# A change to a kernel

A Trainium2 kernel in Tile. Each change is traced through the code before it is run; then its result is given, and at the end why.

## The inputs

From the reference program:

~~~python
kernel_name = 'mk_conv_preact_d2_conv_nhwc96_29db72'
~~~

The reference program's inputs, by name, type and shape:

~~~text
x: float32 [1, 64, 64, 96]
L0_conv_in_proj_w: float32 [96, 384]
L0_conv_conv_w: float32 [192, 1, 3, 3]
L0_conv_conv_b: float32 [192]
L0_conv_x_proj_w: float32 [192, 38]
L0_conv_dt_proj_w: float32 [6, 192]
L0_conv_dt_proj_b: float32 [192]
L0_conv_A_log: float32 [192, 16]
L0_conv_D_skip: float32 [192]
L0_conv_out_proj_w: float32 [192, 96]
L0_conv_ln_g: float32 [192]
L0_conv_ln_b: float32 [192]
L1_conv_W_in: float32 [384, 96]
L1_conv_conv_w: float32 [192, 3]
L1_conv_conv_b: float32 [192]
L1_conv_W_x: float32 [38, 192]
L1_conv_W_dt: float32 [192, 6]
L1_conv_b_dt: float32 [192]
L1_conv_A_log: float32 [192, 16]
L1_conv_D: float32 [192]
L1_conv_W_out: float32 [96, 192]
~~~

## The kernel

This version passes the check below. Parts that the changes do not touch are left out, as marked.

~~~python
import itertools
from contextlib import ExitStack
import numpy as np
import concourse.bass as bass
import concourse.tile as tile
from concourse import mybir
from concourse._compat import with_exitstack
from concourse.masks import make_identity
F32 = mybir.dt.float32
BF16 = mybir.dt.bfloat16
AF = mybir.ActivationFunctionType
ALU = mybir.AluOpType
PSUM = bass.MemoryType.PSUM
DRAM = bass.MemoryType.DRAM
H = W = 64
L = H * W
C = 96
DI = 192
NS = 16
R = 6
E = R + 2 * NS
P = 128
HALF = DI - P
GRP = 3
NB = 512
NCH = L // NB
CH = 1024
NSC = L // CH
GN_EPS = 1e-5
LN_EPS = 1e-5
UNITS = ([(n,) for n in range(NS)], [(n, n + NS // 2) for n in range(NS // 2)])
A_COL = (0, NS)
UNIT = len(UNITS[0]) + len(UNITS[1])
CW = CH + NB
B_ROWS, DT_ROW, C_ROW = 96, 96, 96 + R
ROWS = C_ROW + NS
CB, DTB, DSK, LNG, LNB, ALOG = 0, 2, 4, 6, 8, 10
NVEC = ALOG + NS + NS // 2
# ... lines 39 to 41 left out
    at = (nodes + 1) / 2
# ... lines 43 to 49 left out
DIRS = 4
WT = 192
WIN = WCLASS[0][2]
# ... lines 53 to 56 left out
    at = (nodes + 1) / 2
# ... lines 58 to 64 left out
LOG1P_S, LOG1P_Q = _log1p_quadratics()
# ... lines 66 to 68 left out
    found, at = [], 0
# ... lines 70 to 75 left out
    part, (step, n) = ap.ap
    return bass.AP(ap.tensor, ap.offset + (n - 1) * step, [list(part), [-step, n]])
def group_norm_scale(nc, sb, ps, grp, stats, name):
    mv = sb.tile([C, 2], F32, name=f"mv_{name}")
    nc.vector.bn_aggr(mv, stats)
    mean, dev, rstd = (sb.tile([C, 1], F32, name=f"{x}_{name}") for x in ("mean", "dev", "rstd"))
    p0 = ps.tile([C, 1], F32, tag="gn", name=f"gn0_{name}")
    nc.tensor.matmul(p0, grp, mv[:, 0:1], start=True, stop=True)
    nc.vector.tensor_scalar(mean, p0, 1.0 / GRP, None, ALU.mult)
    nc.vector.tensor_sub(dev, mv[:, 0:1], mean)
    nc.vector.scalar_tensor_tensor(dev, dev, dev, mv[:, 1:2], ALU.mult, ALU.add)
    p1 = ps.tile([C, 1], F32, tag="gn", name=f"gn1_{name}")
    nc.tensor.matmul(p1, grp, dev, start=True, stop=True)
    nc.vector.tensor_scalar(rstd, p1, 1.0 / GRP, GN_EPS, ALU.mult, ALU.add)
    nc.scalar.activation(rstd, rstd, AF.Sqrt)
    nc.vector.reciprocal(rstd, rstd)
    return mean, rstd
# ... lines 93 to 98 left out
    lay = {}
    lay["w_z"] = sb.tile([C, 2, P], F32, name=f"wz_{name}")
    nc.sync.dma_start(lay["w_z"], w_z)
    lay["dt_w"] = sb.tile([R, 2, P], F32, name=f"dtw_{name}")
    nc.sync.dma_start(lay["dt_w"], dt_w)
    for key, src, n in (("w_x", w_x, E), ("w_out", w_out, C)):
        lay[key] = [
            sb.tile([P, n], F32, name=f"{key}0_{name}"),
            sb.tile([HALF, n], F32, name=f"{key}1_{name}"),
        ]
# ... lines 109 to 112 left out
    lay = {}
    lay["vec"] = sb.tile([P, NVEC], F32, name="vec_1")
    nc.sync.dma_start(lay["vec"], vec)
    lay["A"] = minus_exp(nc, sb, lay["vec"], "1")
    lay["w_z"] = sb.tile([C, 2, P], F32, name="wz_1")
    nc.sync.dma_start(lay["w_z"], w_z)
    lay["dt_w"] = sb.tile([DT_ROW + R, 2, P], F32, name="dtw_1")
# ... lines 120 to 124 left out
        for to, src in ((raw, w_x), (w_o, w_out)):
# ... lines 126 to 132 left out
        for copy in range(3):
# ... lines 134 to 145 left out
    cw = sb.tile([C, taps, 2 * P], F32, name=f"cw_{name}")
# ... lines 147 to 153 left out
        col = bass.ts(c, NB)
        for t in range(2):
            pc = ps.tile([P, NB], F32, tag="conv", bufs=3, name=f"pc_{name}_{c}_{t}")
# ... lines 157 to 164 left out
        pd = ps.tile([E, NB], F32, tag="dbl", bufs=2, name=f"pd_{name}_{c}")
# ... lines 166 to 168 left out
    bias = lay["vec"][:, DTB + t : DTB + t + 1]
# ... lines 170 to 176 left out
            pv = ps.tile([P, NB], F32, tag="pv", name=f"pv_{name}_{c}")
            nc.tensor.matmul(pv, lay["dt_w"][:, t, :], low, start=True, stop=True)
# ... lines 179 to 188 left out
    share = P // len(states)
# ... lines 190 to 197 left out
        b, cc, da = [], [], []
        for c in range(NSC):
            b.append(pools["B"].tile([P, CH], F32, tag="B", name=f"B_{tag}_{c}"))
            load_states(nc, b[c], dbl_dram, R, states, c)
            cc.append(pools["C"].tile([P, CH], F32, tag="C", name=f"C_{tag}_{c}"))
            load_states(nc, cc[c], dbl_dram, R + NS, states, c)
            da.append(pools["dA"].tile([P, CH], F32, tag="dA", name=f"dA_{tag}_{c}"))
# ... lines 205 to 251 left out
        stats = sb.tile([C, NCH, nc.vector.BN_STATS_DIM], F32, name=f"stats0{name}")
# ... lines 253 to 255 left out
                nc.tensor.transpose(pt[:, bass.ts(j, P)], xt[:, c * (NB // P) + j, :], k["ident"])
# ... lines 257 to 260 left out
        rows = NB // W
# ... lines 262 to 273 left out
    cw = sb.tile([C, taps, 2 * P], F32, name=f"cw_{name}")
# ... lines 275 to 282 left out
    def __init__(self, of, tc, last=None):
        self.of, self.tc, self.engine, self.last = of, tc, last is not None, last or {}
# ... lines 285 to 304 left out
class Layer0:
    def __init__(self, nc, tc, k, lay, x, w_in, conv_w, w_out, x1, stats, dram, flag):
        self.raw, self.tc, self.nc = nc, tc, Ordered(nc, tc)
        self.k, self.lay, self.x, self.x1, self.stats = k, lay, x, x1, stats
        self.w_in, self.conv_w, self.w_out, self.dram, self.flag = w_in, conv_w, w_out, dram, flag
# ... lines 310 to 316 left out
        rows = self.x.rearrange("(p c) d -> p c d", c=n)
# ... lines 318 to 324 left out
        self.cw = sb.tile([C, 9, 2 * P], F32, name="cw_0")
# ... lines 326 to 331 left out
        self.taps = sb.tile([P, 9], F32, name="taps_0")
# ... lines 333 to 336 left out
        for hf in range(2):
            nc.sync.dma_start(self.w_o[self.half(hf), 1, 0:C], self.w_out[P:DI])
    def front(self, sb, ps):
        nc, k, x1 = self.nc, self.k, self.x1
        n = L // P
        stats = sb.tile([C, NCH, nc.vector.BN_STATS_DIM], F32, name="stats0")
# ... lines 343 to 345 left out
                nc.tensor.transpose(pt[:, j, :], self.xt[:, b * (NB // P) + j, :], k["ident"])
# ... lines 347 to 351 left out
        mean, rstd = group_norm_scale(nc, sb, ps, k["grp"], stats, "0")
        shift = sb.tile([C, 1], F32, name="shift0")
# ... lines 354 to 361 left out
        rows = NB // W
# ... lines 363 to 370 left out
        nc, lay, side = self.nc, self.lay, WT // H
        n = (side + 2) * (W + 2)
        work = sb.tile([P, 2 * CW], F32, tag="wg_0", name="window_work")
        xw, acc = work[:, 0 : 4 * n], work[:, 4 * n : 4 * n + DIRS * WT]
        for cols in range(2):
# ... lines 376 to 411 left out
        for cols in range(2):
            pw = ps.tile([P, 2, side, H], F32, tag="conv", bufs=3, name=f"pw_{cols}")
# ... lines 414 to 431 left out
        for cols in range(2):
# ... lines 433 to 438 left out
        for back in range(2):
# ... lines 440 to 445 left out
        nc, rows, side = self.nc, NB // W, WT // H
        made = []
        def evict():
            to, of = made.pop(0)
            nc.scalar.activation(to, of, AF.Identity, bias=self.lay["vec"][:, CB : CB + 1])
            self.convolved += 1
        for c in range(NCH):
            lo, hi = side if c == 0 else 0, rows - side if c == NCH - 1 else rows
            pc = ps.tile([P, NB], F32, tag="conv", bufs=3, name=f"pc_{c}")
# ... lines 455 to 471 left out
        nc, rows = self.nc, NB // W
        n = (rows + 2) // 2 * (W + 2)
        def project(c):
            px = ps.tile([P, 2, NB], F32, tag="px", name=f"px_{c}")
            for i in range(2):
                for hf in range(2):
                    at = ((2 * c + hf) * rows + i * (rows + 2) // 2) * (W + 2)
                    nc.tensor.matmul(
                        px[self.half(hf), i, 0:n], self.wi[:, P : P + HALF],
                        free(self.pad, (1, n), at=at), start=True, stop=True,
                    )
            xz = sb.tile([P, rows + 2, W + 2], F32, tag="xz", bufs=2, name=f"xz_{c}")
            nc.scalar.copy(free(xz, (n, 2), (1, n)), free(px, (NB, 2), (1, n)))
            return xz
# ... lines 486 to 514 left out
        nc, d4, rows = self.nc, self.k["d4"], WT
# ... lines 516 to 525 left out
        nc, k, lay, uw = self.nc, self.k, self.lay, self.uw
# ... lines 527 to 541 left out
        e, dt, acc, cum = ([None, None] for _ in range(4))
        for t in range(2):
            pv = ps.tile([P, 2, NB], F32, tag="pv", name=f"pvw_{t}")
# ... lines 545 to 567 left out
        def load(key, t):
            flat[key, t] = sb.tile(
                [P, n_cols[t]], F32, name=f"w{key}_{t}"
            )
            share = P // (1 + t)
            for i in range(1 + t):
                nc.sync.dma_start(
                    flat[key, t][i * share : (i + 1) * share, :],
                    rows_dram["BC".index(key), i : i + 1, 0 : n_cols[t]].to_broadcast(
                        [share, n_cols[t]]
                    ),
                )
# ... lines 580 to 586 left out
        last = list(e)
        for i, (_, b) in enumerate(LOG1P_Q):
# ... lines 589 to 605 left out
        da, g = (
            [sb.tile([P, (2 * CW, n_cols[1])[t]], F32, name=f"w{n}_{t}") for t in range(2)]
            for n in ("da", "g")
        )
# ... lines 610 to 644 left out
            nc.vector.tensor_mul(gate, gate, flat["B", t])
# ... lines 646 to 650 left out
            nc.vector.tensor_mul(gate, h, flat["C", t])
# ... lines 652 to 671 left out
        y1 = ps.tile([P, 2, NB], F32, tag="pv", name="wy_1")
# ... lines 673 to 688 left out
        self.z_tiles = [sb.tile([P, 2 * CW], F32, tag=f"w{n}_0", name=f"sz_{n}") for n in ("da", "g")]
    def check(self, sb, ps):
        nc, k, lay = self.nc, self.k, self.lay
# ... lines 692 to 706 left out
        pf = ps.tile([1, P], F32, tag="rows", name="pflag")
        nc.tensor.transpose(pf, worst[1], k["ident"])
# ... lines 709 to 726 left out
    def add_window1(self, y):
        for d in range(DIRS):
# ... lines 729 to 736 left out
            for hf in range(2):
# ... lines 738 to 741 left out
                src = free(
# ... lines 743 to 746 left out
    def sz(self, c):
        return self.z_tiles[c // 2][:, c % 2 * CW : (c % 2 + 1) * CW]
    def project_z(self, c, ps):
        nc, rows, w_z = self.nc, NB // W, self.lay["w_z"]
        for part in range(3):
            pz = ps.tile([P, NB], F32, tag="conv", bufs=3, name=f"pz0_{c}_{part}")
            for hf in (part,) if part < 2 else range(2):
                at = (2 * c + hf) * rows
                xn = self.pad[:, 1 + at : 1 + at + rows, 1 : W + 1]
# ... lines 756 to 762 left out
    def mean_rows(self, tiles, name):
        nc, mones = self.nc, self.k["mones"][0]
        rows = self.rows.tile([P, NB], F32, tag="rows", name=name)
        for t in range(2):
            for b in range(4):
                hf = b % 2
                part, col = (slice(0, P), hf * NB) if t == 0 else (self.half(hf), CH)
# ... lines 770 to 774 left out
    def spread(self, rows, c, name):
        nc, sel = self.nc, self.sel
        bc = self.bc.tile([P, 3, NB], F32, tag="bc", name=name)
        for t in range(2):
            for hf in range(2):
                to, m = (bc[:, hf, :], P) if t == 0 else (bc[self.half(hf), 2, :], HALF)
# ... lines 781 to 784 left out
    def tile(self, shape, name, c, bufs=2):
        return self.sb.tile(shape, F32, tag=name, bufs=bufs, name=f"{name}0_{c}")
    def out(self, c):
        for hf in range(2):
            self.out_half(c, hf)
    def out_half(self, c, hf):
        nc, v = self.nc, self.v[:, c, :]
        cols = slice(c * CH + hf * NB, c * CH + (hf + 1) * NB)
        po = self.po.tile([P, NB], F32, tag="po", name=f"po0_{c}_{hf}")
# ... lines 794 to 796 left out
        half = self.half(hf)
# ... lines 798 to 805 left out
    def deviation(self, pair):
        rows = self.mean_rows([self.sq[2 * pair], self.sq[2 * pair + 1]], f"pq_{pair}")
        self.rstd[pair] = dev = self.tile([P, NB], "dev", pair)
        self.nc.scalar.activation(dev, rows, AF.Sqrt, bias=self.k["ln_eps"])
    def inverse(self, pair):
        self.nc.vector.reciprocal(self.rstd[pair], self.rstd[pair])
    def scale(self, c):
        nc, vec = self.nc, self.lay["vec"]
        bc = self.spread(self.rstd[c // 2], c, f"br_{c}")
        parts = slice(0, CH), slice(CH, CW)
        for t, col in enumerate(parts):
# ... lines 817 to 820 left out
        for t, col in enumerate(parts):
# ... lines 822 to 825 left out
    def norm_and_out(self):
        self.mean, self.sq, self.rstd = {}, {}, {}
        for pair in range(2):
            rows = self.mean_rows([self.v[:, 2 * pair + i, :] for i in range(2)], f"pm_{pair}")
            self.mean[pair] = self.tile([P, NB], "mean", pair)
            self.nc.scalar.copy(self.mean[pair], rows)
        for step, at in (
            (self.center, 0), (self.center, 1), (self.center, 2), (self.deviation, 0),
            (self.center, 3), (self.inverse, 0), (self.scale, 0), (self.scale, 1),
            (self.deviation, 1), (self.inverse, 1), (self.out, 0), (self.scale, 2), (self.out, 1),
            (self.scale, 3), (self.out, 2),
        ):
# ... lines 838 to 840 left out
    def run(self, load):
        nc, tc, side = self.nc, self.tc, WT // H
        with ExitStack() as st:
# ... lines 844 to 847 left out
            cw = ExitStack()
            win = st.enter_context(tc.tile_pool(name="win", bufs=1))
# ... lines 850 to 855 left out
            ) as ps:
                load = load(nc)
# ... lines 858 to 879 left out
            work = self.windows(win, ps)
# ... lines 881 to 887 left out
            pools = [
# ... lines 889 to 896 left out
def layer0_general(nc, tc, k, lay, x, w_in, conv_w, u, xT_dram, dram, keep):
    dbl_rows = dram.tile([E, L], F32, name="dbl_rows")
    dbl_cols = dram.tile([E, L], F32, name="dbl_cols")
    with tc.tile_pool(name="a", bufs=1) as sb, tc.tile_pool(name="ap", bufs=1, space=PSUM) as ps:
        pad, norm = layer0_front(nc, tc, sb, keep, k, x, xT_dram, "g")
        rows = NB // W
        dbl = sb.tile([E, L], F32, name="dbl0")
        conv_in(
            nc, lay, u, sb, ps, w_in, conv_w, 9,
            lambda c, k: pad[:, c * rows + k // 3 : (c + 1) * rows + k // 3, k % 3 : k % 3 + W],
            dbl, "0",
        )
        nc.sync.dma_start(dbl_rows, dbl)
        dblc = sb.tile([E, L], F32, name="dblc")
        nc.vector.tensor_copy(
            dblc.rearrange("p (w h) -> p w h", h=H), dbl.rearrange("p (h w) -> p w h", w=W)
        )
        nc.scalar.dma_start(dbl_cols, dblc)
    for t in range(2):
        with tc.tile_pool(name=f"seq{t}", bufs=5) as seq:
            def seq_tile(name):
                return seq.tile([P, L], F32, tag="seq", name=f"{name}_{t}")
            def cumulate(dt, name):
                cf, cb = seq_tile(f"cf{name}"), seq_tile(f"cb{name}")
                one = k["ones"][:, 0:1].to_broadcast([P, L])
                nc.vector.tensor_tensor_scan(cf, one, dt, 0.0, ALU.mult, ALU.add)
                nc.vector.tensor_tensor_scan(
                    reverse(cb), one, reverse(dt), 0.0, ALU.mult, ALU.add
# ... lines 925 to 931 left out
            with ExitStack() as st:
                pools = {
                    k: st.enter_context(tc.tile_pool(name=f"{k}_{t}", bufs=n))
                    for k, n in (("B", 4), ("C", 4), ("dA", 4), ("g", 1), ("h", 2))
# ... lines 936 to 938 left out
                scan_tile(nc, lay, t, dt, w, gates, dbl_rows, k["fold"], k["gate_bias"], y, pools, f"r{t}")
                dtc, wc = seq_tile("dtc"), seq_tile("wc")
                for to, of in ((dtc, dt), (wc, w)):
                    nc.scalar.copy(
                        to.rearrange("p (w h) -> p w h", h=H), of.rearrange("p (h w) -> p w h", w=W)
                    )
                for c in range(NCH):
                    col = bass.ts(c, NB)
                    nc.vector.scalar_tensor_tensor(
                        u[:, t, col], u[:, t, col], k["d4"][:, t : t + 1], y[:, col], ALU.mult, ALU.add
# ... lines 949 to 951 left out
                scan_tile(nc, lay, t, dtc, wc, gates, dbl_cols, k["fold"], k["gate_bias"], y, pools, f"c{t}")
                for c in range(NCH):
                    nw = NB // H
                    view = u[:, t, :].rearrange("p (h w) -> p w h", w=W)[:, bass.ts(c, nw), :]
                    nc.vector.tensor_add(
                        view, view, y[:, bass.ts(c, NB)].rearrange("p (w h) -> p w h", h=H)
                    )
    return norm
def layer0_out(nc, tc, k, lay, u, mean0, rstd0, xT_dram, x1, stats):
    with tc.tile_pool(name="e", bufs=2) as sb, tc.tile_pool(name="ep", bufs=2, space=PSUM) as ps:
        gsc = [lay["vec"][:, LNG + t : LNG + t + 1] for t in range(2)]
        bsc = [lay["vec"][:, LNB + t : LNB + t + 1] for t in range(2)]
        mones = k["mones"]
        for c in range(NCH):
            col = bass.ts(c, NB)
            pm = ps.tile([P, NB], F32, tag="pm", name=f"pm_{c}")
            over_inner(nc, pm, mones, u[:, 0, col], u[0:HALF, 1, col])
            sq = sb.tile([P, 2, NB], F32, tag="sq", name=f"sq_{c}")
            for t in range(2):
                nc.vector.tensor_sub(u[:, t, col], u[:, t, col], pm)
                nc.scalar.activation(sq[:, t, :], u[:, t, col], AF.Square)
            pq = ps.tile([P, NB], F32, tag="pq", name=f"pq_{c}")
            over_inner(nc, pq, mones, sq[:, 0, :], sq[0:HALF, 1, :])
            sd = sb.tile([P, NB], F32, tag="sd", name=f"sd_{c}")
            nc.scalar.activation(sd, pq, AF.Sqrt, bias=k["ln_eps"])
            nc.vector.reciprocal(sd, sd)
            for t in range(2):
                nc.vector.scalar_tensor_tensor(
                    u[:, t, col], u[:, t, col], gsc[t], sd, ALU.mult, ALU.mult
                )
        for c in range(NCH):
            col = bass.ts(c, NB)
            xc = sb.tile([C, NB], F32, tag="xc", name=f"xc_{c}")
            nc.sync.dma_start(xc, xT_dram[:, col])
            xn = sb.tile([C, NB], F32, tag="xn", name=f"xn_{c}")
            nc.vector.tensor_scalar(xn, xc, mean0, rstd0, ALU.subtract, ALU.mult)
            for t in range(2):
                pz = ps.tile([P, NB], F32, tag="pz", name=f"pz0_{c}_{t}")
                nc.tensor.matmul(pz, lay["w_z"][:, t, :], xn, start=True, stop=True)
                sz = sb.tile([P, NB], F32, tag="sz", name=f"sz0_{c}_{t}")
                nc.scalar.activation(sz, pz, AF.Silu)
                nc.vector.scalar_tensor_tensor(
                    u[:, t, col], u[:, t, col], bsc[t], sz, ALU.add, ALU.mult
                )
            po = ps.tile([C, NB], F32, tag="po", name=f"po0_{c}")
            over_inner(nc, po, lay["w_out"], u[:, 0, col], u[0:HALF, 1, col])
            nc.vector.tensor_add(x1[:, col], po, xc)
            nc.vector.bn_stats(stats[:, c, :], x1[:, col])
class Layer1:
    def __init__(self, nc, tc, st, k, lay, w_in, conv_w, x1, stats, c_dram, out, g):
        self.k, self.lay, self.x1, self.c_dram, self.out = k, lay, x1, c_dram, out
        self.g = g
# ... lines 1004 to 1161 stand in the diff
        self.at, of = s, self.units[s]
        of["C"] = self.tile("C", [P, CH], "C")
        c, i = divmod(s, UNIT)
# ... lines 1165 to 1189 stand in the diff
        )
    def keep_last(self, s):
        i = s % UNIT
        self.nc.scalar.copy(self.last[:, i : i + 1], self.units[s]["h"][:, CH - 1 : CH])
# ... lines 1194 to 1224 stand in the diff
        of, col = self.chunks[c], (slice(0, CH), slice(CH, CW))[t]
        self.at = c
        if t == 0:
# ... lines 1228 to 1292 stand in the diff
                self.spread(s + 1)
            if 0 < s <= n - UNIT:
                self.keep_last(s - 1)
            if s + 2 < n:
                self.decay(s + 2)
            if s < n:
                self.scan(s)
            if 1 <= s <= n:
                self.times_c(s - 1)
            if s >= 2:
# ... lines 1303 to 1313 stand in the diff
    with ExitStack() as st:
        Layer1(nc, tc, st, k, lay, w_in, conv_w, x1, stats, c_dram, out, g).run()
@with_exitstack
def tile_kernel(
    ctx: ExitStack, tc: tile.TileContext, x, w_in0, w_z0, cw0, w_x0, dt_w0, w_out0, vec0,
    w_in1, w_z1, cw1, w_x1, dt_w1, w_out1, vec1, out,
):
    nc = tc.nc
    const = ctx.enter_context(tc.tile_pool(name="const", bufs=1))
    dram = ctx.enter_context(tc.tile_pool(name="dram", bufs=1, space=DRAM))
    k = {}
    k["ident"] = ident = const.tile([P, P], F32, name="ident")
    make_identity(nc, ident)
    both = const.tile([P, P], F32, name="both")
    nc.vector.tensor_copy(both, ident)
    nc.vector.tensor_add(both[:, 0:HALF], both[:, 0:HALF], ident[:, HALF:P])
    nc.vector.tensor_copy(both[:, HALF:P], both[:, 0:HALF])
    k["fold"] = (ident, both)
    k["grp"] = grp = const.tile([C, C], F32, name="grp")
    nc.gpsimd.memset(grp, 1.0)
    for sign, base in ((1, 0), (-1, GRP - 1)):
        nc.gpsimd.affine_select(
            out=grp, in_=grp, compare_op=ALU.is_ge, fill=0.0, base=base,
            pattern=[[-GRP * sign, C // GRP], [0, GRP]], channel_multiplier=sign,
        )
    k["ones"] = const.tile([P, 1], F32, name="ones")
    nc.gpsimd.memset(k["ones"], 1.0)
    mones = const.tile([P, P], F32, name="mones")
    nc.gpsimd.memset(mones, 1.0 / DI)
    k["mones"] = (mones, mones[0:HALF, :])
    k["gate_bias"] = const.tile([P, 1], F32, name="gate_bias")
# ... lines 1345 to 1347 left out
    k["quad"] = const.tile([P, len(LOG1P_Q)], F32, name="quad")
    for i, (a, _) in enumerate(LOG1P_Q):
        nc.gpsimd.memset(k["quad"][:, i : i + 1], a)
# ... lines 1351 to 1355 left out
    def load(nc):
        lay0["vec"] = const.tile([P, NVEC], F32, name="vec_0")
        nc.sync.dma_start(lay0["vec"], vec0)
        yield
        lay0["A"] = minus_exp(nc, const, lay0["vec"], "0")
        nc.scalar.activation(k["root"], k["ones"][:, 0:1], AF.Sqrt)
        k["d4"] = const.tile([P, 2], F32, name="d4")
        nc.vector.tensor_scalar(k["d4"], lay0["vec"][:, DSK : DSK + 2], 4.0, None, ALU.mult)
        yield
        lay0.update(load_layer(nc, const, w_z0, w_x0, dt_w0, w_out0, "0"))
        yield
        lay1.update(load_layer1(nc, const, vec1, w_z1, w_x1, dt_w1, w_out1))
        k["pick"] = pick = const.tile([B_ROWS, NS + NS // 2, P], BF16, name="pick")
        for r in range(0, B_ROWS, 32):
            rows = slice(r, r + 32)
            for first, n, at, cols in (
                (0, NS, 0, slice(0, P)),
                (0, NS // 2, NS, slice(0, HALF)),
                (NS // 2, NS // 2, NS, slice(HALF, P)),
            ):
                width = cols.stop - cols.start
                nc.gpsimd.tensor_copy(
                    pick[rows, at : at + n, cols],
                    free(ident[rows, :], (1, n), (0, width), at=r + first),
                )
        yield
    xT_dram = dram.tile([C, L], F32, name="xT_dram")
    c_dram = dram.tile([NS, L], F32, name="c_dram")
    flag = const.tile([1, 1], mybir.dt.int32, name="flag")
    flag_dram = dram.tile([1, 1], mybir.dt.int32, name="flag_dram")
    def run(general):
        g = "g" if general else ""
        with tc.tile_pool(name=f"one{g}", bufs=1) as one:
            x1 = one.tile([C, L], F32, name=f"x1{g}")
            stats = one.tile([C, NCH, nc.vector.BN_STATS_DIM], F32, name=f"stats1{g}")
            if general:
                with tc.tile_pool(name="res", bufs=1) as res:
# ... lines 1393 to 1396 left out
                    layer0_out(nc, tc, k, lay0, u, *norm, xT_dram, x1, stats)
            else:
                Layer0(
                    nc, tc, k, lay0, x, w_in0, cw0, w_out0, x1, stats, dram, flag
                ).run(load)
                nc.sync.dma_start(flag_dram, flag)
            layer1(nc, tc, k, lay1, w_in1, cw1, x1, stats, c_dram, out, g)
# ... lines 1404 to 1413 left out
def kernel(**inputs):
# ... lines 1415 to 1446 left out
    args.append(nc.dram_tensor("out_0", (L, C), F32, kind="ExternalOutput").ap())
# ... lines 1448 to 1451 left out
~~~

## The check

Each version is built for the chip and then run in the instruction-level simulator with its race detector on. The run must end, and the outputs must be finite and agree with the reference within bounds. A version can fail by a data race, a semaphore race, a deadlock, NaN or inf, wrong values, a read of memory that it has not written, or a refusal by the build. The simulator fills memory that was never written with NaN and refuses most reads of bytes that still belong to an earlier tile. Tile gives a tile its slot at its first write; tiles of one tag take their slots in the order in which the code first writes them, while other ready work may be reordered; a deadlock over slots is found when the kernel is built. The race detector takes semaphore waits and drains, with what follows from them, as order. Queue order serves between TensorE's matmuls and transposes, except in the row-tile case below; on another engine it does not order a compute instruction's write after an earlier compute instruction's read, whatever the distance. It also counts as data races, when nothing orders them, two engines on one PSUM bank and 32-partition quadrant, reads included; two matmuls from different row tiles of one tiling mode into one bank and quadrant; and two Pool instructions in which different Q7 cores both read or both write the same 16 partitions, the cores being counted from each operand's start partition. A wait on an engine's compute instruction covers its earlier compute instructions. Most reads of SBUF or PSUM bytes last written under another tensor's name are refused, padding included.

## Change 1, to the kernel above

~~~diff
--- before.py
+++ after.py
@@ -1004,158 +1004,172 @@
         self.pools = {
             n: st.enter_context(tc.tile_pool(name=f"{n}_1{g}", bufs=b))
             for n, b in (
-                ("fix", 1), ("xn", 1), ("uz", 2), ("sp", 1), ("dt", 2), ("dup", 2), ("dbl", 1),
-                ("parts", 2), ("split", 1), ("C", 6), ("dA", 4), ("h", 3), ("v", 1), ("ob", 2),
+                ("fix", 1), ("xn", 2), ("uz", 2), ("sp", 1), ("dt", 2), ("dup", 2), ("dbl", 1),
+                ("parts", 2), ("split", 1), ("C", 6), ("dA", 4), ("h", 3), ("v", 1), ("oc", 1), ("ob", 2),
             )
         }
         fix = self.pools["fix"]
         cw = tap_weights(nc, fix, w_in, conv_w, 3, f"1{g}")
         self.cw = cw
         with tc.tile_pool(name=f"gn1{g}", bufs=1, space=PSUM) as ps:
-            mean, self.rstd = group_norm_scale(nc, fix, ps, k["grp"], stats, f"1{g}")
+            self.mean, self.rstd = group_norm_scale(nc, fix, ps, k["grp"], stats, f"1{g}")
         self.shift = fix.tile([C, 1], F32, name=f"shift1{g}")
         nc.vector.scalar_tensor_tensor(
-            self.shift, mean, -1.0, self.rstd, ALU.mult, ALU.mult
+            self.shift, self.mean, -1.0, self.rstd, ALU.mult, ALU.mult
         )
         self.diag = fix.tile([P, 2, P], F32, name=f"diag{g}")
         for t in range(2):
-            nc.vector.tensor_scalar(
+            nc.gpsimd.tensor_scalar(
                 self.diag[:, t, :], k["ident"], lay["vec"][:, DSK + t : DSK + t + 1], None, ALU.mult
             )
         self.last = fix.tile([P, UNIT], F32, name=f"last{g}")
-        for n, b, width in (("f", 2, CH), ("y0", 1, CH), ("y1", 1, NB), ("misc", 1, NB)):
+        for n, b in (("f", 2), ("y0", 1), ("y1", 1), ("misc", 1)):
             self.pools[n] = st.enter_context(
                 tc.tile_pool(name=f"{n}_1{g}", bufs=b, space=PSUM)
             )
         self.nc = Ordered(nc, tc)
-        self.warm = True
     def tile(self, pool, shape, name, dtype=F32):
         return self.pools[pool].tile(shape, dtype, tag=name, name=f"{name}{self.g}_{self.at}")
-    def misc(self, shape, name):
-        if self.warm:
-            shape = [shape[0], CH // NB, *shape[1:]]
-            at = self.pools["f"].tile(shape, F32, tag="f", name=f"{name}{self.g}_{self.at}")
-            return at[:, 0]
-        return self.pools["misc"].tile(shape, F32, tag="misc", name=f"{name}{self.g}_{self.at}")
+    def misc(self, c, shape, name):
+        return self.pools["misc"].tile(shape, F32, tag="misc", name=f"{name}{self.g}_{c}")
     def half1(self, hf):
         return slice(hf * HALF, (hf + 1) * HALF)
-    def both_tiles(self, c, name, taps, evict):
-        nc = self.nc
-        for hf in range(2):
-            self.at = c
-            ps = self.misc([P, NB], f"{name}0{hf}")
-            for j, (w, xn) in enumerate(taps):
-                nc.tensor.matmul(
-                    ps, w[:, 0:P], xn[:, hf * NB : hf * NB + NB],
+    def part(self, q):
+        return slice(q * NB, (q + 1) * NB)
+    def vec(self, col, q):
+        t = q // 2
+        return self.lay["vec"][:, col + t : col + t + 1]
+    def product(self, ps, q, taps):
+        for j, (w, xn) in enumerate(taps):
+            for hf in (q,) if q < 2 else range(2):
+                self.nc.tensor.matmul(
+                    ps if q < 2 else ps[self.half1(hf), :],
+                    w[:, 0:P] if q < 2 else w[:, P : P + HALF], xn[:, self.part(hf)],
                     start=(j == 0), stop=(j == len(taps) - 1),
                 )
-            evict(0, slice(hf * NB, hf * NB + NB), ps)
-            yield
-        self.at = c
-        ps = self.misc([P, NB], f"{name}1")
-        for j, (w, xn) in enumerate(taps):
-            for hf in range(2):
-                nc.tensor.matmul(
-                    ps[self.half1(hf), :], w[:, P : P + HALF], xn[:, hf * NB : hf * NB + NB],
-                    start=(j == 0), stop=(j == len(taps) - 1),
-                )
-        evict(1, slice(CH, CW), ps)
-        yield
-    def front_u(self, c, of):
-        nc, lay = self.nc, self.lay
+                yield
+    def conv_taps(self, xn):
+        return [(self.cw[:, j, :], xn[:, j : j + CH]) for j in range(3)]
+    def z_taps(self, xn):
+        return [(self.lay["w_z"].rearrange("c t p -> c (t p)"), xn[:, 2 : 2 + CH])]
+    def dt_taps(self, dbl):
+        rows = slice(DT_ROW, DT_ROW + R)
+        return [(self.lay["dt_w"][rows].rearrange("r t p -> r (t p)"), dbl[rows, :])]
+    def front_x(self, c):
+        nc, of = self.nc, self.chunks[c]
         self.at = c
         of["xn"] = xn = self.tile("xn", [C, CH + 2], "xn")
-        back = 2 if c else 0
-        if not c:
-            nc.gpsimd.memset(xn[:, 0:2], 0.0)
         nc.scalar.activation(
-            xn[:, 2 - back :], self.x1[:, c * CH - back : (c + 1) * CH], AF.Identity,
+            xn, self.x1[:, c * CH - 2 : (c + 1) * CH], AF.Identity,
             scale=self.rstd, bias=self.shift,
         )
         of["u"] = u = self.tile("uz", [P, CW], "u")
         yield
-        def with_bias(t, col, ps):
-            nc.scalar.activation(
-                u[:, col], ps, AF.Identity, bias=lay["vec"][:, CB + t : CB + t + 1]
-            )
-        yield from self.both_tiles(
-            c, "pc", [(self.cw[:, j, :], xn[:, j : j + CH]) for j in range(3)], with_bias
-        )
-    def front_z(self, c, of):
+        for q in range(3):
+            ps = self.misc(c, [P, NB], f"pc{q}")
+            yield from self.product(ps, q, self.conv_taps(xn))
+            nc.scalar.activation(u[:, self.part(q)], ps, AF.Identity, bias=self.vec(CB, q))
+    def front_z(self, c):
+        of = self.chunks[c]
         self.at = c
-        of["sz"] = sz = self.tile("uz", [P, CW], "sz")
-        w_z = self.lay["w_z"].rearrange("c t p -> c (t p)")
-        yield from self.both_tiles(
-            c, "pz", [(w_z, of["xn"][:, 2 : 2 + CH])],
-            lambda t, col, ps: self.nc.scalar.copy(sz[:, col], ps),
-        )
+        of["sz"] = self.tile("uz", [P, CW], "sz")
+        for q in range(3):
+            ps = self.misc(c, [P, NB], f"pz{q}")
+            yield from self.product(ps, q, self.z_taps(of["xn"]))
+            self.nc.scalar.copy(of["sz"][:, self.part(q)], ps)
     def silu(self, *tiles):
         for a in tiles:
             self.nc.scalar.activation(a, a, AF.Silu)
-    def front_dbl(self, c, of):
-        nc, lay, u = self.nc, self.lay, of["u"]
+    def project(self, c, hf, ps):
+        nc, w_x, u = self.nc, self.lay["w_x"], self.chunks[c]["u"]
+        half = self.half1(hf)
+        nc.tensor.matmul(ps, w_x[0], u[:, self.part(hf)], start=True, stop=False)
+        yield
+        nc.tensor.matmul(ps, w_x[1][half, :], u[half, CH:CW], start=False, stop=True)
+        yield
+    def write_c(self, c, hf):
+        col = slice(c * CH + hf * NB, c * CH + (hf + 1) * NB)
+        self.nc.sync.dma_start(
+            self.c_dram[:, col], self.chunks[c]["dbl"][C_ROW : C_ROW + NS, self.part(hf)]
+        )
+    def front_dbl(self, c):
+        of = self.chunks[c]
         self.at = c
         of["dbl"] = dbl = self.tile("dbl", [ROWS, CH], "dbl")
         for hf in range(2):
-            self.at = c
-            ps = self.misc([ROWS, NB], f"pd{hf}")
-            half = self.half1(hf)
-            nc.tensor.matmul(
-                ps, lay["w_x"][0], u[:, hf * NB : hf * NB + NB], start=True, stop=False
-            )
-            nc.tensor.matmul(ps, lay["w_x"][1][half, :], u[half, CH:CW], start=False, stop=True)
-            nc.scalar.copy(dbl[:, hf * NB : hf * NB + NB], ps)
-            if hf:
-                nc.sync.dma_start(self.c_dram[:, bass.ts(c, CH)], dbl[C_ROW : C_ROW + NS, :])
-            yield
-    def front_v(self, c, of):
-        nc, lay, dbl = self.nc, self.lay, of["dbl"]
+            ps = self.misc(c, [ROWS, NB], f"pd{hf}")
+            yield from self.project(c, hf, ps)
+            self.nc.scalar.copy(dbl[:, self.part(hf)], ps)
+            self.write_c(c, hf)
+    def front_v(self, c):
+        nc, of = self.nc, self.chunks[c]
         self.at = c
         of["e"], of["dt"] = e, dt = self.tile("sp", [P, CW], "e"), self.tile("dt", [P, CW], "dt")
-        def v_parts(t, col, ps):
-            bias = lay["vec"][:, DTB + t : DTB + t + 1]
-            nc.scalar.activation(e[:, col], ps, AF.Abs, bias=bias)
-            nc.scalar.activation(dt[:, col], ps, AF.Relu, bias=bias)
-        rows = slice(DT_ROW, DT_ROW + R)
-        yield from self.both_tiles(
-            c, "pv", [(lay["dt_w"][rows].rearrange("r t p -> r (t p)"), dbl[rows, :])], v_parts
-        )
-    def front_dt(self, c, of):
-        nc, e, dt = self.nc, of["e"], of["dt"]
-        nc.scalar.activation(e, e, AF.Exp, scale=-1.0)
+        for q in range(3):
+            ps = self.misc(c, [P, NB], f"pv{q}")
+            yield from self.product(ps, q, self.dt_taps(of["dbl"]))
+            nc.scalar.activation(e[:, self.part(q)], ps, AF.Abs, bias=self.vec(DTB, q))
+            nc.scalar.activation(dt[:, self.part(q)], ps, AF.Relu, bias=self.vec(DTB, q))
+    def front_dt(self, c, *cols):
+        nc, of = self.nc, self.chunks[c]
+        e, dt = of["e"], of["dt"]
         self.at = c
-        acc, last = self.tile("sp", [P, CW], "acc"), e
+        if "acc" not in of:
+            of["acc"], of["q"] = self.tile("sp", [P, CW], "acc"), self.tile("sp", [P, CW], "q")
+        acc, q = of["acc"], of["q"]
+        for col in cols:
+            nc.scalar.activation(e[:, col], e[:, col], AF.Exp, scale=-1.0)
+        last = e
         for i, (_, b) in enumerate(LOG1P_Q):
-            self.at = f"{c}_{i}"
-            q = self.tile("sp", [P, CW], "q")
-            nc.scalar.activation(q, e, AF.Square, bias=self.k["quad"][:, i : i + 1])
-            nc.vector.scalar_tensor_tensor(acc, q, b, last, ALU.add, ALU.mult)
+            for col in cols:
+                nc.scalar.activation(
+                    q[:, col], e[:, col], AF.Square, bias=self.k["quad"][:, i : i + 1]
+                )
+            yield
+            for col in cols:
+                nc.vector.scalar_tensor_tensor(
+                    acc[:, col], q[:, col], b, last[:, col], ALU.add, ALU.mult
+                )
             last = acc
-            yield
-        nc.vector.scalar_tensor_tensor(dt, acc, LOG1P_S, dt, ALU.mult, ALU.add)
+        yield
+        for col in cols:
+            nc.vector.scalar_tensor_tensor(
+                dt[:, col], acc[:, col], LOG1P_S, dt[:, col], ALU.mult, ALU.add
+            )
+    def front_w(self, c, *cols, engine):
+        of = self.chunks[c]
+        if "w" not in of:
+            self.at = c
+            of["w"] = self.tile("dt", [P, CW], "w")
+        for col in cols:
+            engine.tensor_mul(of["w"][:, col], of["dt"][:, col], of["u"][:, col])
+    def front_dup(self, c):
+        of = self.chunks[c]
         self.at = c
-        w = self.tile("dt", [P, CW], "w")
-        (nc.gpsimd if c else nc.vector).tensor_mul(w, dt, of["u"])
-        dt1, w1 = self.tile("dup", [P, CH], "dt1"), self.tile("dup", [P, CH], "w1")
-        for to, src in ((dt1, dt), (w1, w)):
+        of["dup"] = {}
+        for name in ("dt", "w"):
+            of["dup"][name] = to = self.tile("dup", [P, CH], f"{name}1")
             for share in range(2):
                 for hf in range(2):
-                    nc.sync.dma_start(
-                        to[self.half1(share), hf * NB : hf * NB + NB], src[self.half1(hf), CH:CW]
-                    )
-        of["dts"], of["w"] = (dt[:, 0:CH], dt1), (w[:, 0:CH], w1)
-        yield
-    def front_b(self, c, of):
-        nc, dbl = self.nc, of["dbl"]
+                    self.nc.sync.dma_start(
+                        to[self.half1(share), self.part(hf)], of[name][self.half1(hf), CH:CW]
+                    )
+    def of_unit(self, name, s):
+        c, i = divmod(s, UNIT)
+        of = self.chunks[c]
+        return of[name][:, 0:CH] if i < NS else of["dup"][name]
+    def front_b(self, c):
+        nc, dbl = self.nc, self.chunks[c]["dbl"]
         self.at = c
-        of["B"] = parts = self.tile("parts", [B_ROWS, CH], "parts", BF16)
+        self.chunks[c]["B"] = parts = self.tile("parts", [B_ROWS, CH], "parts", BF16)
         rest = self.tile("split", [B_ROWS, CH], "rest")
         mid = self.tile("split", [B_ROWS, CH], "mid", BF16)
         nc.scalar.copy(parts, dbl[0:B_ROWS, :])
         nc.gpsimd.tensor_sub(rest, dbl[0:B_ROWS, :], parts)
         yield
-        nc.scalar.copy(parts[32:64, :], rest[32:64, :])
-        nc.scalar.copy(mid[64:96, :], rest[64:96, :])
+        on = nc.scalar.copy if c else nc.gpsimd.tensor_copy
+        on(mid[64:96, :], rest[64:96, :])
+        on(parts[32:64, :], rest[32:64, :])
         nc.gpsimd.tensor_sub(parts[64:96, :], rest[64:96, :], mid[64:96, :])
         yield
     def load(self, s):
@@ -1165,25 +1179,24 @@
         load_states(self.nc, of["C"], self.c_dram, 0, (UNITS[0] + UNITS[1])[i], c)
     def decay(self, s):
         self.at = s
-        c, i = divmod(s, UNIT)
+        i = s % UNIT
         self.units[s]["dA"] = da = self.tile("dA", [P, CH], "dA")
         self.nc.scalar.activation(
-            da, self.chunks[c]["dts"][i // NS], AF.Exp, scale=self.lay["A"][:, i : i + 1]
+            da, self.of_unit("dt", s), AF.Exp, scale=self.lay["A"][:, i : i + 1]
         )
     def spread(self, s):
         self.at = s
         c, i = divmod(s, UNIT)
         self.units[s]["f"] = f = self.tile("f", [P, CH], "f")
         for hf in range(2):
-            col = bass.ts(hf, NB)
             self.nc.tensor.matmul(
-                f[:, col], self.k["pick"][:, i, :], self.chunks[c]["B"][:, col],
-                start=True, stop=True,
+                f[:, self.part(hf)], self.k["pick"][:, i, :],
+                self.chunks[c]["B"][:, self.part(hf)], start=True, stop=True,
             )
     def scan(self, s):
         self.at, of = s, self.units[s]
         c, i = divmod(s, UNIT)
-        self.nc.vector.tensor_mul(of["f"], of["f"], self.chunks[c]["w"][i // NS])
+        self.nc.vector.tensor_mul(of["f"], of["f"], self.of_unit("w", s))
         of["h"] = self.tile("h", [P, CH], "h")
         self.nc.vector.tensor_tensor_scan(
             of["h"], of["dA"], of["f"], self.last[:, i : i + 1] if c else 0.0, ALU.mult, ALU.add
@@ -1194,31 +1207,31 @@
     def times_c(self, s):
         of = self.units[s]
         self.nc.gpsimd.tensor_mul(of["C"], of["C"], of["h"])
+    def skip(self, c, q):
+        of, self.at = self.chunks[c], c
+        if q == 0:
+            of["y0"] = self.tile("y0", [P, CH], "y0")
+        if q == 2:
+            of["y1"] = self.tile("y1", [P, NB], "y1")
+        self.nc.tensor.matmul(
+            of["y1"] if q == 2 else of["y0"][:, self.part(q)], self.diag[:, q // 2, :],
+            of["u"][:, self.part(q)], start=True, stop=False,
+        )
     def fold(self, s):
         nc, k, terms = self.nc, self.k, self.units[s]["C"]
         c, i = divmod(s, UNIT)
-        of, self.at = self.chunks[c], c
-        if i == 0:
-            of["y0"] = self.tile("y0", [P, CH], "y0")
-        if i == NS:
-            of["y1"] = self.tile("y1", [P, NB], "y1")
-            nc.tensor.matmul(
-                of["y1"], self.diag[:, 1, :], of["u"][:, CH:CW], start=True, stop=False
-            )
+        of = self.chunks[c]
         for hf in range(2):
-            col = bass.ts(hf, NB)
             if i == 0:
-                nc.tensor.matmul(
-                    of["y0"][:, col], self.diag[:, 0, :], of["u"][:, col], start=True, stop=False
-                )
+                self.skip(c, hf)
             if i < NS:
                 nc.tensor.matmul(
-                    of["y0"][:, col], k["fold"][0], terms[:, col],
+                    of["y0"][:, self.part(hf)], k["fold"][0], terms[:, self.part(hf)],
                     start=False, stop=(i == NS - 1),
                 )
             else:
                 nc.tensor.matmul(
-                    of["y1"][self.half1(hf), :], k["fold"][1][:, 0:HALF], terms[:, col],
+                    of["y1"][self.half1(hf), :], k["fold"][1][:, 0:HALF], terms[:, self.part(hf)],
                     start=False, stop=(i == UNIT - 1),
                 )
     def gate(self, c, t):
@@ -1228,65 +1241,164 @@
             of["v"] = self.tile("v", [P, CW], "v")
         self.nc.vector.tensor_mul(of["v"][:, col], of[f"y{t}"], of["sz"][:, col])
     def back(self, c):
-        nc, k, lay, of = self.nc, self.k, self.lay, self.chunks[c]
-        self.gate(c, 1)
-        v = of["v"]
-        yield
+        nc, k, w_out, v = self.nc, self.k, self.lay["w_out"], self.chunks[c]["v"]
         for hf in range(2):
-            self.at = c
-            po = self.misc([P, NB // P, C], f"po{hf}")
+            self.at = f"{c}_{hf}"
+            half, cols = self.half1(hf), slice(c * CH + hf * NB, c * CH + (hf + 1) * NB)
+            po = self.misc(c, [C, NB], f"po{hf}")
+            products = (
+                (k["ident"][0:C, 0:C], self.x1[:, cols]), (w_out[0], v[:, self.part(hf)]),
+                (w_out[1][half, :], v[half, CH:CW]),
+            )
+            for i, (w, of) in enumerate(products):
+                nc.tensor.matmul(po, w, of, start=(i == 0), stop=(i == 2))
+                yield
+            oc = self.tile("oc", [C, NB], "oc")
+            nc.scalar.copy(oc, po)
+            pt = self.misc(c, [P, NB // P, C], f"pt{hf}")
+            for j in range(NB // P):
+                nc.tensor.transpose(pt[:, j, :], oc[:, j * P : (j + 1) * P], k["ident"][0:C, 0:C])
+            yield
+            ob = self.tile("ob", [P, NB // P, C], "ob")
+            nc.scalar.copy(ob, pt)
+            nc.sync.dma_start(self.out[cols].rearrange("(k p) d -> p k d", p=P), ob)
+    def start(self):
+        nc, of = self.nc, self.chunks[0]
+        self.at = 0
+        xn = of["xn"] = self.tile("xn", [C, CH + 2], "xn")
+        nc.gpsimd.memset(xn[:, 0:2], 0.0)
+        nc.vector.tensor_scalar(
+            xn[:, 2 : 2 + NB], self.x1[:, 0:NB], self.mean, self.rstd, ALU.subtract, ALU.mult
+        )
+        nc.scalar.activation(
+            xn[:, 2 + NB :], self.x1[:, NB:CH], AF.Identity, scale=self.rstd, bias=self.shift
+        )
+        u = of["u"] = self.tile("uz", [P, CW], "u")
+        dbl = of["dbl"] = self.tile("dbl", [ROWS, CH], "dbl")
+        e, dt = of["e"], of["dt"] = self.tile("sp", [P, CW], "e"), self.tile("dt", [P, CW], "dt")
+        def bank(pool, shape, name):
+            self.at = name
+            return self.tile(pool, shape, pool)
+        pc = bank("f", [P, 2, NB], "pc")
+        pd = bank("f", [ROWS, 2, NB], "pd")
+        pv = bank("y0", [P, 2, NB], "pv")
+        pc1, pv1 = self.misc(0, [P, NB], "pc1"), bank("y1", [P, NB], "pv1")
+        def conv0(hf):
+            for _ in self.product(pc[:, hf], hf, self.conv_taps(xn)):
+                pass
+            nc.scalar.activation(
+                u[:, self.part(hf)], pc[:, hf], AF.Silu, bias=self.vec(CB, hf)
+            )
+        def conv1(hf):
             half = self.half1(hf)
-            for j in range(NB // P):
-                at = hf * NB + j * P
-                for i, (lhsT, rhs) in enumerate((
-                    (v[:, at : at + P], lay["w_out"][0]),
-                    (v[half, CH + j * P : CH + (j + 1) * P], lay["w_out"][1][half, :]),
-                    (self.x1[:, c * CH + at : c * CH + at + P], k["ident"][0:C, 0:C]),
-                )):
-                    nc.tensor.matmul(po[:, j, :], lhsT, rhs, start=(i == 0), stop=(i == 2))
-            ob = self.tile("ob", [P, NB // P, C], "ob")
-            nc.scalar.copy(ob, po)
-            nc.sync.dma_start(
-                self.out[c * CH + hf * NB : c * CH + (hf + 1) * NB].rearrange(
-                    "(k p) d -> p k d", p=P
-                ),
-                ob,
-            )
+            for j, (w, x) in enumerate(self.conv_taps(xn)):
+                nc.tensor.matmul(
+                    pc1[half, :], w[:, P : P + HALF], x[:, self.part(hf)],
+                    start=(j == 0), stop=(j == 2),
+                )
+            nc.scalar.activation(
+                u[half, CH:CW], pc1[half, :], AF.Silu, bias=self.vec(CB, 2)[half, :]
+            )
+        def project(hf):
+            for _ in self.project(0, hf, pd[:, hf]):
+                pass
+            nc.vector.tensor_copy(dbl[:, self.part(hf)], pd[:, hf])
+            self.write_c(0, hf)
+        def v(q):
+            ps = pv[:, q] if q < 2 else pv1
+            for _ in self.product(ps, q, self.dt_taps(dbl)):
+                pass
+            nc.scalar.activation(e[:, self.part(q)], ps, AF.Abs, bias=self.vec(DTB, q))
+            nc.vector.tensor_scalar(
+                dt[:, self.part(q)], ps, self.vec(DTB, q), 0.0, ALU.add, ALU.max
+            )
+        conv0(0)
+        conv1(0)
+        conv0(1)
+        project(0)
+        conv1(1)
+        v(0)
+        project(1)
+        v(1)
+        for s in range(3):
+            self.load(s)
+        work = self.front_b(0)
+        next(work)
+        v(2)
+        pz = bank("f", [P, 2, NB], "pz")
+        for q in range(2):
+            for _ in self.product(pz[:, q], q, self.z_taps(xn)):
+                pass
+        pz1 = self.misc(0, [P, NB], "pz1")
+        for _ in self.product(pz1, 2, self.z_taps(xn)):
+            pass
+        for _ in work:
+            pass
+        tile0 = self.part(0), self.part(1)
+        for _ in self.front_dt(0, *tile0):
+            pass
+        self.front_w(0, *tile0, engine=nc.vector)
+        for s in range(2):
+            self.decay(s)
+        self.at = 0
+        sz = of["sz"] = self.tile("uz", [P, CW], "sz")
+        for q in range(3):
+            nc.scalar.copy(sz[:, self.part(q)], pz[:, q] if q < 2 else pz1)
+    def late(self):
+        tile1 = self.part(2)
+        yield from self.front_dt(0, tile1)
+        self.front_w(0, tile1, engine=self.nc.gpsimd)
+        yield
+        self.front_dup(0)
+        yield
+    def together(self, *works):
+        for _ in itertools.zip_longest(*works):
             yield
     def between(self, c):
-        yield from () if c + 1 == NSC else self.front_u(c + 1, self.chunks[c + 1])
+        of, more = self.chunks[c], c + 1 < NSC
+        if c == 0:
+            yield from self.together(self.late(), self.front_x(1))
+        elif more:
+            yield from self.conv
+        else:
+            for _ in range(3):
+                yield
+        self.silu(*((self.chunks[c + 1]["u"],) if more else ()), of["sz"])
         if c:
-            yield from self.back(c - 1)
-        if c + 1 < NSC:
-            after, this = self.chunks[c + 1], self.chunks[c]
-            yield from self.front_z(c + 1, after)
-            self.silu(after["u"], after["sz"], *(() if c else (this["sz"],)))
-            yield from self.front_dbl(c + 1, after)
-            yield from self.front_v(c + 1, after)
-            yield from self.front_dt(c + 1, after)
-            yield from self.front_b(c + 1, after)
+            self.gate(c - 1, 1)
+        if more:
+            yield from self.front_z(c + 1)
+            yield from self.front_dbl(c + 1)
+        self.skip(c, 2)
+        yield
+        back = self.back(c - 1) if c else ()
+        if more:
+            yield from self.together(self.front_v(c + 1), self.front_b(c + 1))
+            yield from self.together(self.front_softplus(c + 1), back)
+        else:
+            yield from back
+        if c + 2 < NSC:
+            self.conv = self.front_x(c + 2)
+            yield from itertools.islice(self.conv, 10)
+    def front_softplus(self, c):
+        yield from self.front_dt(c, slice(0, CW))
+        self.front_w(c, slice(0, CW), engine=self.nc.gpsimd)
+        yield
+        self.front_dup(c)
+        yield
     def run(self):
         n = NSC * UNIT
         self.chunks = [{} for _ in range(NSC)]
         self.units = [{} for _ in range(n)]
-        of = self.chunks[0]
-        for step in (self.front_u(0, of),):
-            for _ in step:
-                pass
-        self.silu(of["u"])
-        for step in (self.front_dbl, self.front_b, self.front_v, self.front_dt, self.front_z):
-            for _ in step(0, of):
-                pass
-        self.warm = False
-        for s in range(3):
-            self.load(s)
-        for s in range(2):
-            self.decay(s)
+        self.start()
         self.spread(0)
         for s in range(n + 2):
             c, i = divmod(s, UNIT)
-            if i == 0 and c < NSC:
-                work = self.between(c)
+            if c < NSC:
+                if i == 0:
+                    work = self.between(c)
+                for _ in range(2 if c == 0 or i % 2 else 1):
+                    next(work, None)
             if s + 3 < n:
                 self.load(s + 3)
             if s + 1 < n:
@@ -1303,11 +1415,10 @@
                 self.fold(s - 2)
             if i == NS + 2:
                 self.gate(c, 0)
-            if c < NSC and i >= (0 if c + 1 < NSC else 3):
-                next(work, None)
             if i == UNIT - 1:
                 for _ in work:
                     pass
+        self.gate(NSC - 1, 1)
         for _ in self.back(NSC - 1):
             pass
 def layer1(nc, tc, k, lay, w_in, conv_w, x1, stats, c_dram, out, g):
~~~

### Trace

1. The hunks in order.
- Pools: "xn" goes from 1 to 2 buffers, "oc" (1) is new. `self.mean` is kept. `diag` moves to gpsimd. PSUM pools lose their width field.
- `misc` always uses the one misc bank. `product`, `conv_taps`, `z_taps`, `dt_taps` replace `both_tiles`, yielding per matmul.
- Fronts use `self.chunks`. `write_c` is per half. `front_dt` takes column ranges and has one `q` per chunk. `front_w` and `front_dup` are split out. In `front_b`, chunk 0 copies on Pool.
- `of_unit` picks dt and w. `skip` issues the diag matmuls, y1's now from `between`.
- `back` forms [C, NB] products, copies to `oc`, transposes to `pt`, then `ob`, then DMA.
- `start`, `late`, `together`, `between`, `front_softplus` and `run` set a new schedule.

2. Space. PSUM: f is 2 x 2 banks, y0 2, y1 1, misc 1, in all 8. The `gn1` pool closes first. `pc`, `pd`, `pz` are [.., 2, NB], the size of an f slot; `pv` fits y0, `pv1` fits y1. SBUF grows by about 4104 + 2048 bytes. Layer1 tiles as printed: cw 3072, diag 1024, xn 8208, uz 24576, sp 18432, dt 24576, dup 16384, dbl 4096, parts 4096, split 6144, C 24576, dA 16384, h 12288, v 6144, oc 2048, ob 3072: 175120. With x1 and its stats 191696. Printed constants come to roughly 16 KiB. That is near 208000 bytes of the about 208 KiB that the Trainium skill's page on SBUF leaves after the descriptor scratch. The temporaries of `tap_weights` and of `load_layer1` are left out, so the total cannot be closed; a small margin remains as a risk.

3. `diag` on Pool: ident, vec and diag are all SBUF, so the engine may touch them. Each half writes the same partitions from start 0. The pick copies read `ident[rows]` from starts 32 and 64, thus on other cores than this full read. They belong to `load` inside Layer0. Is something between? The fix tiles stand where Layer0's pools were, and the release of those is a wait; no printed line opens an unordered path.

4. `start` by hand. xn: memset 0:2, vector 2:514, scalar 514:1026, all 1026 columns. conv0(0) fills u[:, 0:512]; conv1(0) fills u[0:64, 1024:1536]; conv0(1) fills 512:1024; project(0) reads exactly u part 0 and half 0. conv1(1) precedes project(1). v(0) reads dbl part 0, v(1) part 1, v(2) both. Does conv1(1) with start=True damage half 0? The PSUM page has the clear act on the quadrants written, here partitions 64 to 127; half 0 is untouched. pd takes K=128 and then K=64, one bank per half, the same pair as before the change.

5. Bank sharing in v(q): scalar Abs and vector add/max both read one bank. These are accesses to one tile's same bank, which Tile serialises across engines. The vector operand list is one PSUM tensor, a pointer scalar and an immediate, legal. `max(ps + bias, 0)` equals the former Relu.

6. Slots in `start`. f's order is pc, pd, pz, f_0, f_1. pz follows pc's evacuations; f_0 takes pd's place after both copies; f_1 takes pz's after the sz copies, which stand before `spread(1)` at s=0. misc: pc1, pz1, then pc0 of chunk 1, each after its reader. y0's pv is read before fold(0); y1's pv1 before `skip(0, 2)`. These close.

7. Pool copies in `front_b(0)`: `on(mid[64:96, :], rest[64:96, :])` reads what the full `tensor_sub` wrote, but core 0 reads what core 4 wrote. The GPSIMD page asks for a semaphore wait there. It is a read after write of a named tile, which Tile turns into a wait; the second copy and the last sub follow it on the same data. The two copies write different tiles and partitions. The last sub reads rest[64:96] on the same cores as the first copy.

8. `gate(c - 1, 1)` now stands in `between`. Unit 23 of chunk c-1 is folded at i=1 of chunk c. Could the gate come before? `front_x` yields 1 + 3 + 3 + 6 = 13 times; `islice(self.conv, 10)` uses 10, leaving 3. Calls for c>0 are 1 at i=0 and 2 at i=1, exactly those 3. The gate falls in call 4, at i=2, after the fold. For c=3 three bare yields give the same count. After the loop the last gate follows fold(95) at s=97.

9. The misc group left open by `islice`: three of six matmuls of q=2 are issued and the slot is held. `back` ended before, and between(c+1) resumes the conv first, so no other misc tile comes between. Interleaved matmuls go to f, y0 and y1, other banks.

10. y1: `skip(c, 2)` must precede fold of unit 16 at i=18. For c=1, z yields 4 (calls 4 to 7), dbl 4 (8 to 11), skip is call 12, at i=7. For c=0 the opening pair takes 13 calls unless the left-out length K of LOG1P_Q exceeds 10, then 8, skip at call 22, i=10. For c=3, call 4. The old y1 is read by the gate first. `start=True` covers 128 partitions, so both halves accumulate on it.

11. v has one slot; `gate(c, 0)` writes v(c) at i=18. back(c-1) must read v(c-1) before. For c=1, front_v uses calls 13 to 16, back's products are calls 17 to 19 and 21 to 23; call 24 is at i=15. That is before i=18. For c=3 it is earlier still.

12. Other slots. sz(c+1) is first written after gate(c-1, 1) read sz(c-1). u(c+2) is first written late in between(c); u(c) was last read by skip(c, 0..1) at i=2 and skip(c, 2). xn(c+2) follows z(c). e, acc, q of chunk 1 follow `late`, which finishes first in `together`. dbl(c+1) follows the earlier chunk's v and b. dt, w and dup of c-1 end before chunk c begins. C(s+3) follows fold(s-3).

13. Values ready in time. decay(16) needs dup["dt"] at s=14; `late` makes it about call K+3, two calls a unit, early for a small K. e, dt part 2 come from v(2). Silu of sz(0) is at call 14, i=6, before the gate at 18; of sz(c) at i=2 otherwise. Each u is passed through Silu once: chunk 0 in `start`, others in `between`. dt of chunk c+1 is due at i=22 and complete well before; the i=23 drain finishes the rest. load at i=21 follows both `write_c`.

14. `back`: K=96, M=96 identity on x1, then w_out[0] with v part hf, then the half rows with v[half, CH:CW] give [C, NB]. Both operands of the third start at the same 0 or 64. Transpose j uses ident[0:96, 0:96] and writes pt[:, j, :], 384 floats in one bank. Token j*128+p matches "(k p) d". pt shares misc with po after the oc copy. In the loop, names after yields take a stale `self.at`; oc and ob get s-1 or c+1, and by hand hf 0 and hf 1 fall at different s.

15. Forecast. No fault is met. The riskiest new access is `gate(c - 1, 1)` with the y1 slot taken by `skip(c, 2)`; it is closed by `islice(self.conv, 10)` together with `range(2 if c == 0 or i % 2 else 1)`, which put the gate at i=2. The remaining doubt is SBUF space in left-out lines. The version is expected to pass.

Verdict before the run: it passes the check (chance of passing: 83 in 100).

### Result

The version passed the check.

## Why change 1 passed

A near version deadlocked:

~~~text
DeadlockException: Deadlock detected!
Tile y1_3_2571 (needed by I-2572, InstMatmult from kernel.py::294) is waiting for a slot of tag 'y1' of pool 'y1_1' (bufs=1); all of that tag's slots are held by y1_2_2230.
Tile C_77_2588 (needed by I-2589, InstDMACopy from kernel.py::294) is waiting for a slot of tag 'C' of pool 'C_1' (bufs=6); all of that tag's slots are held by C_71_2498, C_72_2513, C_73_2527, C_74_2541, C_75_2555, C_76_2573.
If the tiles on a line above must be live at the same time, raise bufs= for their tag or give some of them another tag.
  line 1559, in kernel: with tile.TileContext(nc) as tc:
~~~

From that version to this one:

~~~diff
--- before.py
+++ after.py
@@ -1362,6 +1362,6 @@
             yield from self.conv
         else:
-            yield
-            yield
+            for _ in range(3):
+                yield
         self.silu(*((self.chunks[c + 1]["u"],) if more else ()), of["sz"])
         if c:
~~~

The tightest place is the single y1 slot as chunk c begins. Unit 23 of chunk c-1 is folded by `self.fold(s - 2)` at i=1, near the end of the iteration. `self.gate(c - 1, 1)` must read y1 after that, and `self.skip(c, 2)` may then take the slot.

The pump makes one call at i=0, two at i=1 and one at i=2, all before that iteration's fold. Three yields must therefore come first. For c=1 and c=2 they are the 13 - 10 left in `self.conv`; for c=3 they are `for _ in range(3):`. The gate then runs in call 4, at i=2, and for c=3 the skip with it.

The near version had two yields, for c=3 only. Call 3, at s=73, ran gate and skip before `fold(71)`. The first write of y1_3 waits for y1_2, which a later fold in code order must still write. That fold, likely queued behind the skip matmul on TensorE, also holds C_71, so `load(77)` at s=74 finds C_71 to C_76 holding all six slots. The message names exactly these tiles, and y1_3 precedes C_76, the load of s=73. The rule, that Tile gives a tile its slot at its first write, is a stated rule of the check; the counts come from the code.

On a chip. No chip run of this version is shown, and a pass in the simulator leaves that open.

The trace in hindsight. Step 8 decided it: it counted three bare yields for c=3 and put the gate in call 4, after the fold. Step 10 placed `skip(3, 2)` in that same call. Recounted, both hold, as do the 175120 and 191696 bytes of step 2. Step 15 credits only `islice(self.conv, 10)` and the `range`; for c=3 the three yields do that work, as step 8 has it.

Step 2 rested on left-out temporaries and a rough constant total; the pass settles that the space suffices. Step 3 guessed at the wait between the `pick` copies and the `diag` writes; the pass settles that the check reports no race there. The length K of `LOG1P_Q` in steps 10 and 13 is not printed; the result shows the schedule works with it.

To carry over. When work pumped from a generator reads a one-slot accumulator and hands its slot to the next chunk, count the `next` calls against the yields in every branch, the last chunk's filler included, and compare the call with the iteration of the last fold.
